# A change to a kernel

A Trainium2 kernel in raw Bass. Each change is traced through the code before it is run; then its result is given, and at the end why.

## The inputs

From the reference program:

~~~python
kernel_name = 'mk_xattn_ffn_d1_seqx_r8_9e6e47'
~~~

The reference program's inputs, by name, type and shape:

~~~text
x: float32 [16, 128, 256]
fside_S2_0: float32 [128]
ctx_2048: float32 [16, 128, 256]
L0_xattn_k: float32 [16, 256]
L0_ffn_Wg: float32 [16, 256]
L0_ffn_W1: float32 [16, 176, 256]
L0_ffn_W3: float32 [16, 176, 256]
L0_ffn_W2: float32 [16, 256, 176]
L0_ffn_Ws1: float32 [352, 256]
L0_ffn_Ws3: float32 [352, 256]
L0_ffn_Ws2: float32 [256, 352]
~~~

## The kernel

This version passes the check below. Parts that the changes do not touch are left out, as marked.

~~~python
from contextlib import ExitStack
import numpy as np
import concourse.bass as bass
from concourse import mybir
ALU = mybir.AluOpType
ACT = mybir.ActivationFunctionType
AX_X = mybir.AxisListType.X
F32 = mybir.dt.float32
BF16 = mybir.dt.bfloat16
I32 = mybir.dt.int32
U32 = mybir.dt.uint32
P = 128
B, D, L = 16, 128, 256
H, C = 16, 8
HH = H // 2
UNITS = B * D // P
LB = L // P
KV = HH * P
EPS = 1e-5
E, TOPK, G = 16, 4, 4
GE = E // G
TOP_G = 2
INTER = 176
HI = INTER // 2
NSH = 2
TOK = B * D
REGION = TOK + P
TILES = TOK * TOPK // P + E
ROW = L + 2 * E
SW = NSH * INTER
CHUNKS = tuple((c, min(P, SW - c)) for c in range(0, SW, P))
GT = 4
GROUPS = UNITS // GT
TB = GT
BATCHES = UNITS // TB
ROUTE0 = 6
# ... lines 37 to 45 stand in the diff
    with ExitStack() as ctx:
        def sb(name, shape, dt=F32):
            return ctx.enter_context(nc.sbuf_tensor(name, shape, dt))
        def sem(name):
            return ctx.enter_context(nc.semaphore(name))
        heads_ps = [ctx.enter_context(nc.psum_tensor(f"heads{i}", [P, 1024], F32)) for i in range(2)]
        bank = [heads_ps[i // 2][:, i % 2 * 512:(i % 2 + 1) * 512] for i in range(4)]
        bank += [ctx.enter_context(nc.psum_tensor(f"bank{i}", [P, 512], F32)) for i in range(4, 8)]
        w13 = sb("w13", [P, E, LB, 2 * INTER])
        ws13 = sb("ws13", [P, LB, 2, SW])
# ... lines 56 to 59 left out
        ctx_rep = sb("ctx_rep", [P, 2, HH, L])
        kv = sb("kv", [P, 2, LB, KV])
        prod = sb("prod", [P, 2, HH // 2, L])
        ctx_n = sb("ctx_n", [P, 2, L])
        ctx_tr = sb("ctx_tr", [P, 2, LB, P])
        v = sb("v", [P, 2, L])
        vc = sb("vc", [P, 2, L])
        skip = sb("skip", [P, 2, L])
        spread = sb("spread", [P, L])
        resid = sb("resid", [P, UNITS, L])
        rows = sb("rows", [P, UNITS, ROW])
        xn_tr_all = sb("xn_tr_all", [P, UNITS, LB, P])
# ... lines 72 to 76 left out
        ident = sb("ident", [P, P])
# ... lines 78 to 81 left out
        before = sb("before", [P, P], BF16)
# ... lines 83 to 88 left out
        io_t = sb("io_t", [1, TILES])
        pad_row = sb("pad_row", [P, 2, ROW])
        top8 = sb("top8", [P, UNITS, 8])
        top_i = sb("top_i", [P, UNITS, 8], U32)
# ... lines 93 to 99 stand in the diff
        wide_rep = ctx_rep[:].rearrange("p q h l -> p (q h l)")
        NE = TB * E
        SMALL = 192
        ROUTING = 18 * NE + SMALL
        tmp = [late[:, 0:ROUTING], late[:, ROUTING:2 * ROUTING], late[:, 0:ROUTING], wide_rep[:, 0:ROUTING]]
        wide_m = kv_flat[0:1, 2048:2048 + TILES * E].rearrange("p (t e) -> p t e", e=E)
        meta = kv_flat[0:1, 2048 + TILES * E:2048 + TILES * (E + 6)].rearrange("p (i t) -> p i t", i=6)
# ... lines 107 to 111 left out
        xg = [carve(ROW) for _ in range(DEPTH)]
        x_tr = [carve(L).rearrange("p (b n) -> p b n", b=LB) for _ in range(2)]
        act1 = [carve(INTER) for _ in range(2)]
        hid = [carve(INTER) for _ in range(2)]
        hid_tr = [carve(2 * P)[0:HI, :].rearrange("p (b n) -> p b n", b=2) for _ in range(2)]
        y_sb = [carve(L) for _ in range(DEPTH)]
        picked = carve(2 * DEPTH).rearrange("p (b i) -> p b i", i=2)
        act_s = [kv_flat[:, 3 * GT * P:4 * GT * P], prod[:, 0, 0:2, :].rearrange("p h l -> p (h l)")]
# ... lines 120 to 134 stand in the diff
        tr_ps = bank[6][:, 0:L].rearrange("p (b n) -> p b n", b=LB)
        xn_ps = bank[7][:, 0:L].rearrange("p (b n) -> p b n", b=LB)
        logit_ps = bank[7][:, 256:256 + E]
        rank_ps = [bank[i][:, at:at + NE].rearrange("p (t e) -> p t e", e=E) for i, at in
                   ((5, 256), (5, 256), (6, 0), (6, NE))]
        count_ps = bank[6][:, 256:256 + UNITS * E].rearrange("p (t e) -> p t e", e=E)
        up_ps = [bank[i][:, 0:2 * INTER] for i in (0, 1)]
        ht_ps = [bank[i][0:HI, 0:2 * P].rearrange("p (b n) -> p b n", b=2) for i in (2, 3)]
        dn_ps = [bank[i][:, 0:L] for i in (4, 5)]
        xt_ps = [bank[i][:, 0:L].rearrange("p (b n) -> p b n", b=LB) for i in (6, 7)]
        wait_taken = sem("wait_taken")
        toep_in = [sem(f"toep_in{n}") for n in range(4)]
        bias_in, wg_in, wsh_in, w_in = sem("bias_in"), sem("wg_in"), sem("wsh_in"), sem("w_in")
        x_in = [sem(f"x_in{n}") for n in range(5)]
        ctr_in, cn_in, cr_in = ([sem(f"{n}{q}") for q in range(2)] for n in ("ctx_tr_in", "ctx_n_in", "ctx_rep_in"))
        const = sem("const")
        skipw_ready, sums_ready = sem("skipw_ready"), sem("sums_ready")
        m1, q1, e1, p1, b1 = sem("mean1"), sem("square1"), sem("vareps1"), sem("rstd1"), sem("shift1")
        v_ready, vc_ready, vt_ps = sem("v_ready"), sem("vc_ready"), sem("vt_ps")
        kv_ready = sem("kv_ready")
        conv_done, prod_ready, even_done, sum_done = sem("conv_done"), sem("prod_ready"), sem("even_done"), sem("sum_done")
        g_done, skip_ready, xa_ready, resid_ready = sem("g_done"), sem("skip_ready"), sem("xa_ready"), sem("resid_ready")
        m2, q2, e2, p2, b2 = sem("mean2"), sem("square2"), sem("vareps2"), sem("rstd2"), sem("shift2")
        row_ready, xt_done, xnt_all = sem("row_ready"), sem("xt_done"), sem("xnt_all")
        logits_done, logits_ready = sem("logits_done"), sem("logits_ready")
        r = sem("route_step")
        counted, pad_ready = sem("counted"), sem("pad_ready")
        mx_sub, exp_done, sel_ready, rank_done, slots_ready, map_ready = (
            sem("mx_sub"), sem("exp_done"), sem("sel_ready"), sem("rank_done"), sem("slots_ready"), sem("map_ready"))
        scattered, padded = sem("scattered"), sem("padded")
        s_up, s_silu, s_hid, s_down = sem("shared_up"), sem("shared_silu"), sem("shared_hid"), sem("shared_down")
        rows_in = [sem(f"rows_in{b}") for b in range(DEPTH)]
        xtr_ps, xtr_ready, up_done, silu_done, hid_ready, ht_done, htr_ready, dn_done = (
# ... lines 168 to 178 stand in the diff
            part = v[:, q, :]
            return bass.AP(part.tensor, part.offset + P - 1, [list(part.ap[0]), [P, LB], [-1, P]])
        def at_least(eng, s, n):
            if isinstance(n, int) and n <= 0:
                return
            eng.wait_ge(s, n)
        def part(eng):
            eng.sem_inc(wait_taken, 1)
# ... lines 187 to 199 stand in the diff
            def load_x(lo, hi, landed):
                sp.dma_start(resid[:, lo:hi, :], x_d[lo:hi].rearrange("u p l -> p u l")).then_inc(landed, 16)
            def load_tr(u):
                if u >= 2:
                    sp.wait_ge(kv_ready, u - 1)
                sp.dma_start(ctx_tr[:, u % 2, :, :].rearrange("p b n -> p (b n)"), ctxt_d[u]).then_inc(ctr_in[u % 2], 16)
            def load_n(u):
# ... lines 207 to 209 left out
                sp.dma_start(ctx_n[:, u % 2, :], ctx_d[u]).then_inc(cn_in[u % 2], 16)
            def load_rep(u):
                if u >= 2:
                    sp.wait_ge(prod_ready, (u - 1) * 2)
                src = ctxr_d[u].unsqueeze(1).to_broadcast([2 * C, C, HH * L])
                sp.dma_start(ctx_rep[:, u % 2, :, :].rearrange("p h l -> p (h l)"), src).then_inc(cr_in[u % 2], 16)
            def load_expert(e, landed):
                sp.dma_start(w13[:, bass.ds(e, 1), :, :].rearrange("p a b n -> p (a b n)"),
                             w13_d[:, bass.ds(e, 1), :, :].rearrange("p a b n -> p (a b n)")).then_inc(landed, 16)
                sp.dma_start(w2[:, bass.ds(e, 1), :, :].rearrange("p a b n -> p (a b n)"),
                             w2_d[:, bass.ds(e, 1), :, :].rearrange("p a b n -> p (a b n)")).then_inc(landed, 16)
# ... lines 221 to 236 left out
            for u in range(2, UNITS):
# ... lines 238 to 242 left out
                elif u == 12:
                    sp.dma_start(ws13[:], ws13_d).then_inc(wsh_in, 16)
# ... lines 245 to 250 left out
            with sp.Fori(E - LATE, E) as e:
                load_expert(e, w_in)
            sp.wait_ge(pad_ready, 1)
            with sp.Fori(0, E) as e:
                at = sp.value_load(pad_at[0:1, bass.ds(e, 1)], min_val=0, max_val=E * REGION)
                sp.dma_start(rows_d[bass.ds(at, P)], pad_row[:, 0, :]).then_inc(padded, 16)
            sp.dma_start(rows_d[E * REGION:E * REGION + P], pad_row[:, 1, :]).then_inc(padded, 16)
            sp.wait_ge(map_ready, 1)
# ... lines 259 to 294 stand in the diff
                nc.scalar.activation(spread[:], x, ACT.Identity, scale=-1.0 / L, accum_out=ln[:, u, 0:1]).then_inc(m, 1)
                act.wait_ge(m, u + 1)
                nc.scalar.activation(spread[:], x, ACT.Square, bias=ln[:, u, 0:1], accum_out=ln[:, u, 1:2]
                                     ).then_inc(sq, 1)
                act.wait_ge(sq, u + 1)
                nc.scalar.activation(ln[:, u, 2:3], ln[:, u, 1:2], ACT.Identity, scale=1.0 / L, bias=eps[:]
# ... lines 301 to 307 left out
            def shift1(u):
                act.wait_ge(p1, u + 1)
                nc.scalar.activation(ln1[:, u, 4:5], ln1[:, u, 0:1], ACT.Identity, scale=ln1[:, u, 3:4]).then_inc(b1, 1)
            def shift2(u):
                act.wait_ge(p2, u + 1)
                nc.scalar.activation(ln2[:, u, 4:5], ln2[:, u, 0:1], ACT.Identity, scale=ln2[:, u, 3:4]).then_inc(b2, 1)
            def norm1(u):
# ... lines 315 to 318 left out
                nc.scalar.activation(v_forward(u % 2), resid[:, u, :].rearrange("p (b n) -> p b n", b=LB), ACT.Identity,
                                     bias=ln1[:, u, 4:5], scale=ln1[:, u, 3:4]).then_inc(v_ready, 1)
            def norm2(u):
                act.wait_ge(b2, u + 1)
                nc.scalar.activation(rows[:, u, 0:L], resid[:, u, :], ACT.Identity,
                                     bias=ln2[:, u, 4:5], scale=ln2[:, u, 3:4]).then_inc(row_ready, 1)
            def copy_xn(u):
                act.wait_ge(xt_done, u + 1)
                nc.scalar.activation(xn_tr_all[:, u, :, :], xn_ps, ACT.Copy).then_inc(xnt_all, 1)
            def copy_logits(u):
                act.wait_ge(logits_done, u + 1)
                nc.scalar.activation(logits[:, u, :], logit_ps, ACT.Copy).then_inc(logits_ready, 1)
# ... lines 331 to 356 left out
            def src_tr(w, p):
                if not (isinstance(w, int) and w < 2):
                    act.wait_ge(up_done, w - 1)
                act.wait_ge(xtr_ps, w + 1)
                nc.scalar.activation(x_tr[p], xt_ps[p], ACT.Copy).then_inc(xtr_ready, 1)
            def silu(w, p):
                act.wait_ge(up_done, w + 1)
                if not (isinstance(w, int) and w < 2):
                    act.wait_ge(hid_ready, w - 1)
                nc.scalar.activation(act1[p], up_ps[p][:, 0:INTER], ACT.Silu).then_inc(silu_done, 1)
            def store_y(t, p, b, before):
                act.wait_ge(dn_done, t + 1)
                at_least(act, y_sent[b], before * 16)
                nc.scalar.activation(y_sb[b], dn_ps[p], ACT.Copy).then_inc(y_ready, 1)
            def silu_shared(s):
                rows_c = CHUNKS[s % len(CHUNKS)][1]
# ... lines 373 to 375 left out
                nc.scalar.activation(act_s[s % 2][0:rows_c, :], bank[2 * (s % 2)][0:rows_c, :], ACT.Silu
# ... lines 377 to 392 left out
            nc.scalar.preload_act_table(ACT.Silu)
            for s in range(3, GROUPS * len(CHUNKS)):
                silu_shared(s)
            src_tr(0, 0)
# ... lines 397 to 412 stand in the diff
            def done(ins):
                n[0] += 1
                ins.then_inc(const, 1)
                pool.wait_ge(const, n[0])
            done(nc.gpsimd.memset(neg_half[:], -0.5))
            done(nc.gpsimd.memset(eps[:], EPS))
            done(nc.gpsimd.memset(ident[:], 0.0))
            done(nc.gpsimd.affine_select(out=ident[:], in_=ident[:], compare_op=ALU.not_equal, fill=1.0, base=0,
# ... lines 421 to 447 left out
            def scatter(u, choices):
                pool.wait_ge(slots_ready, u // TB + 1)
                pool.wait_ge(row_ready, u + 1)
                for k in choices:
                    pool.indirect_dma_start(
                        rows_d, bass.IndirectOffsetOnAxis(ap=slot_i[:, u, k:k + 1].bitcast(U32), axis=0),
                        rows[:, u, :], None).then_inc(scattered, 16)
# ... lines 455 to 489 left out
            x_work(UNITS - 1)
            rstd2(UNITS - 1)
            for u in range(UNITS - ROUTE0 - TB, UNITS):
# ... lines 493 to 506 stand in the diff
                dve.wait_ge(ctr_in[u % 2], 16 * (u // 2 + 1))
                dve.wait_ge(vt_ps, u + 1)
                if u >= 2:
                    dve.wait_ge(conv_done, 2 * (u - 1))
                nc.vector.tensor_tensor(
                    kv[:, u % 2, :, :].rearrange("p b (g i j) -> p (b g) i j", i=C, j=C),
                    tr_ps.rearrange("p b (g i) -> p (b g) i", i=C).unsqueeze(3).to_broadcast([P, LB * 2 * HH, C, C]),
                    ctx_tr[:, u % 2, :, :].rearrange("p b (g j) -> p (b g) j", j=C).unsqueeze(2)
                    .to_broadcast([P, LB * 2 * HH, C, C]), ALU.mult).then_inc(kv_ready, 1)
            def product(u, par):
# ... lines 517 to 521 left out
                nc.vector.tensor_tensor(prod[:, par, :, :], y_ps[par], ctx_rep[:, u % 2, par::2, :],
                                        ALU.mult).then_inc(prod_ready, 1)
            def add_x(u):
                dve.wait_ge(sum_done, u + 1)
                nc.vector.tensor_tensor(resid[:, u, :], o_ps, resid[:, u, :], ALU.add).then_inc(xa_ready, 1)
            def skip_term(u):
# ... lines 528 to 530 left out
                nc.vector.tensor_tensor(skip[:, u % 2, :], g_ps, ctx_n[:, u % 2, :], ALU.mult).then_inc(skip_ready, 1)
# ... lines 532 to 538 left out
            def then(ins):
                n[0] += 1
                ins.then_inc(r, 1)
                dve.wait_ge(r, n[0])
            def flat(b, i):
                return tmp[b][:, i * NE:(i + 1) * NE]
            def te(b, i):
                return flat(b, i).rearrange("p (t e) -> p t e", e=E)
            def tgg(b, i):
                return flat(b, i).rearrange("p (t g o) -> p t g o", g=G, o=G)
            def small(b, at, width):
                return tmp[b][:, 10 * NE + at:10 * NE + at + width]
            def onehot(b):
                return tmp[b][:, 10 * NE + SMALL:14 * NE + SMALL].rearrange("p (t k e) -> p t k e", t=TB, k=TOPK)
            def wide(b):
                return tmp[b][:, 14 * NE + SMALL:18 * NE + SMALL]
            def tiles_of(b):
                return slice(b * TB, (b + 1) * TB)
            def less_max(b):
                lg = logits[:, tiles_of(b), :]
                mx = small(b, 0, TB)
                dve.wait_ge(logits_ready, (b + 1) * TB)
# ... lines 561 to 582 left out
            def keep_groups(b):
                rank, top = small(b, 64, TB * G), small(b, 96, TB * G)
# ... lines 585 to 590 left out
            def choose(b):
                for t in range(TB):
                    last = nc.vector.max(top8[:, b * TB + t, :], te(b, 5)[:, t, :])
                then(last)
                for t in range(TB):
                    last = nc.vector.max_index(top_i[:, b * TB + t, :], top8[:, b * TB + t, :], te(b, 5)[:, t, :])
                then(last)
            def choices(b):
                idx_f = small(b, 128, TB * TOPK).rearrange("p (t k) -> p t k", k=TOPK)
                then(nc.vector.tensor_copy(idx_f, top_i[:, tiles_of(b), 0:TOPK]))
                then(nc.vector.tensor_tensor(onehot(b), idx_f.unsqueeze(3).to_broadcast([P, TB, TOPK, E]),
                                             io_e[:].unsqueeze(1).unsqueeze(1).to_broadcast([P, TB, TOPK, E]),
                                             ALU.is_equal))
            def marks(b):
                then(nc.vector.tensor_tensor(te(b, 4), onehot(b)[:, :, 0, :], onehot(b)[:, :, 1, :], ALU.add))
                then(nc.vector.tensor_tensor(te(b, 6), onehot(b)[:, :, 2, :], onehot(b)[:, :, 3, :], ALU.add))
                then(nc.vector.tensor_tensor(te(b, 7), te(b, 4), te(b, 6), ALU.add))
                nc.vector.tensor_copy(sel_bf[:, tiles_of(b), :], te(b, 7)).then_inc(sel_ready, 1)
# ... lines 609 to 617 stand in the diff
            def slot_of_expert(b):
                dve.wait_ge(rank_done, b + 1)
                then(nc.vector.tensor_tensor(te(b, 2), rank_ps[b],
                                             io_reg[:].unsqueeze(1).to_broadcast([P, TB, E]), ALU.add))
            def slots(b):
                wv = wide(b).rearrange("p (t k e) -> p t k e", k=TOPK, e=E)
                then(nc.vector.tensor_tensor(wv, onehot(b), te(b, 2).unsqueeze(2).to_broadcast([P, TB, TOPK, E]),
                                             ALU.mult))
# ... lines 626 to 630 left out
            upto = [meta[:, 1, 0:E], meta[:, 1, E:2 * E]]
            def rows_per_expert():
                dve.wait_ge(counted, 1)
                then(nc.vector.tensor_reduce(cnt, count_ps[0:1].rearrange("p t e -> p e t"), AX_X, ALU.add))
                nc.vector.tensor_tensor(pad_at[:], cnt, io_reg[0:1, :], ALU.add).then_inc(pad_ready, 1)
# ... lines 636 to 651 left out
            def tiles_before():
                then(nc.vector.tensor_tensor(wide_m, wide_m, tiles_e.unsqueeze(1).to_broadcast([1, TILES, E]),
                                             ALU.mult))
            def count_before():
                then(nc.vector.tensor_reduce(meta[:, 3, :], wide_m, AX_X, ALU.add))
            def first_rows():
                then(nc.vector.tensor_tensor(meta[:, 4, :], io_t[:], meta[:, 3, :], ALU.subtract))
                then(nc.vector.tensor_scalar(meta[:, 5, :], meta[:, 2, :], float(REGION), None, ALU.mult))
# ... lines 660 to 671 stand in the diff
                                                    ALU.add, ALU.mult))
                nc.vector.tensor_tensor(tile_e[:], meta[:, 3, :], meta[:, 2, :], ALU.add).then_inc(map_ready, 1)
            for u in range(UNITS):
                b, stage = (u - ROUTE0) // TB, (u - ROUTE0) % TB
# ... lines 676 to 705 left out
            def hidden(t, p, b):
                dve.wait_ge(silu_done, t + 1)
                if not (isinstance(t, int) and t < 2):
                    dve.wait_ge(ht_done, t - 1)
                dve.wait_ge(taken, t + 1)
                nc.vector.scalar_tensor_tensor(hid[p], act1[p], picked[:, b, 0:1], up_ps[p][:, INTER:],
                                               ALU.mult, ALU.mult).then_inc(hid_ready, 1)
            def copy_h(w, p):
                dve.wait_ge(ht_done, w + 1)
                if not (isinstance(w, int) and w < 2):
                    dve.wait_ge(dn_done, w - 1)
                nc.vector.tensor_copy(hid_tr[p], ht_ps[p]).then_inc(htr_ready, 1)
            def hidden_shared(s):
# ... lines 719 to 722 left out
                    dve.wait_ge(s_down, GT * (g - 1))
                nc.vector.tensor_tensor(hid_s[g % 2][0:rows_c, c, :], act_s[s % 2][0:rows_c, :],
                                        bank[2 * (s % 2) + 1][0:rows_c, :], ALU.mult).then_inc(s_hid, 1)
            def add_z(u):
# ... lines 727 to 738 stand in the diff
                nc.vector.tensor_copy(picked[:, b, :].unsqueeze(2),
                                      src[:, L:].rearrange("p (i e) -> p i e", e=E)[:, :, bass.ds(e, 1)]
                                      ).then_inc(taken, 1)
            def place(t, b, before):
                at_least(dve, y_sent[b], before * 16)
                nc.vector.tensor_copy(dest_i[b][:, 0:1], picked[:, b, 1:2]).then_inc(dest_ready, 1)
# ... lines 745 to 787 left out
            add_z(9)
            tiles_before()
            count_before()
            hidden_shared(10)
# ... lines 792 to 798 stand in the diff
            add_z(13)
            add_z(14)
            add_z(15)
            def routed_step(t, b, before):
                take(t, b, before)
                if not (isinstance(t, int) and t == 0):
# ... lines 805 to 822 stand in the diff
                pe.wait_ge(v_ready, u + 1)
                if u >= 1:
                    pe.wait_ge(kv_ready, u)
                for blk in range(LB):
                    last = nc.tensor.transpose(tr_ps[:, blk, :], v[:, u % 2, blk * P:(blk + 1) * P], ident[:])
                last.then_inc(vt_ps, 1)
            def convolve(u, par):
# ... lines 830 to 837 left out
                for i in range(HH // 2):
# ... lines 839 to 841 left out
                    last = nc.tensor.matmul(y_ps[par][:, i, P:], kv[:, q, 1, h * P:(h + 1) * P],
                                            toep[:, q * HH + h, 0:P], start=False, stop=True)
                last.then_inc(conv_done, 1)
            def sums(u, par):
# ... lines 846 to 850 left out
                for c in range(4):
                    last = nc.tensor.matmul(bank[4][32 * c:32 * c + 32, 0:L], sum_i[:, par, :],
                                            prod[:, par, c, :], start=par == 0, stop=par == 1)
                last.then_inc(sum_done if par else even_done, 1)
# ... lines 855 to 861 left out
            def transpose_xn(u):
# ... lines 863 to 866 left out
                for blk in range(LB):
                    last = nc.tensor.transpose(xn_ps[:, blk, :], rows[:, u, blk * P:(blk + 1) * P], ident[:])
                last.then_inc(xt_done, 1)
            def router(u):
# ... lines 871 to 873 left out
                for blk in range(LB):
                    last = nc.tensor.matmul(logit_ps, xn_tr_all[:, u, blk, :], wg[:, blk, :],
                                            start=blk == 0, stop=blk == LB - 1)
                last.then_inc(logits_done, 1)
            def ranks(b):
                lo, hi = b * TB, (b + 1) * TB
                pe.wait_ge(sel_ready, b + 1)
                if b < 2:
                    pe.wait_ge(skip_ready, ROUTE0 + TB * b + 3)
# ... lines 883 to 885 left out
                for t in range(hi - 1):
                    to = max(t + 1, lo)
                    last = nc.tensor.matmul(rank_ps[b][:, to - lo:, :], ones[:],
                                            sel_bf[:, t:t + 1, :].to_broadcast([P, hi - to, E]),
                                            start=False, stop=t == hi - 2)
                last.then_inc(rank_done, 1)
# ... lines 892 to 908 left out
                if u >= 2:
                    router(u - 2)
            expert_of = [pe.alloc_register(f"expert_of{b}") for b in range(DEPTH)]
            def up(t, p, b):
                pe.reg_load(expert_of[b], tile_e[0:1, bass.ds(t, 1)])
                e = pe.snap(expert_of[b], min_val=0, max_val=E - 1)
                if not (isinstance(t, int) and t < 2):
                    pe.wait_ge(hid_ready, t - 1)
                pe.wait_ge(xtr_ready, t + 1)
                for blk in range(LB):
                    last = nc.tensor.matmul(up_ps[p], x_tr[p][:, blk, :],
                                            w13[:, bass.ds(e, 1), blk, :].rearrange("p a n -> p (a n)"),
                                            start=blk == 0, stop=blk == LB - 1)
                last.then_inc(up_done, 1)
            def turn_h(w, p):
                pe.wait_ge(hid_ready, w + 1)
                if not (isinstance(w, int) and w < 2):
                    pe.wait_ge(htr_ready, w - 1)
                for c in range(2):
# ... lines 928 to 936 stand in the diff
                if not (isinstance(t, int) and t < 2):
                    pe.wait_ge(xtr_ready, t - 1)
                for blk in range(LB):
                    last = nc.tensor.transpose(xt_ps[p][:, blk, :], src[:, blk * P:(blk + 1) * P], ident[:])
                last.then_inc(xtr_ps, 1)
            def up_shared(s):
# ... lines 943 to 947 left out
                for w in range(2):
                    for blk in range(LB):
                        last = nc.tensor.matmul(
# ... lines 951 to 953 left out
                last.then_inc(s_up, 1)
            def down_shared(u):
# ... lines 956 to 959 left out
                for c, (_, rows_c) in enumerate(CHUNKS):
                    last = nc.tensor.matmul(dn_ps[u % 2], hid_s[g % 2][0:rows_c, c, i * P:(i + 1) * P],
                                            ws2[0:rows_c, c, :], start=c == 0, stop=c == len(CHUNKS) - 1)
                last.then_inc(s_down, 1)
            def down(t, p, b):
                e = pe.snap(expert_of[b], min_val=0, max_val=E - 1)
                if not (isinstance(t, int) and t < 2):
                    pe.wait_ge(y_ready, t - 1)
                pe.wait_ge(htr_ready, t + 1)
                for c in range(2):
                    last = nc.tensor.matmul(dn_ps[p], hid_tr[p][:, c, :],
                                            w2[:, bass.ds(e, 1), c, :].rearrange("p a n -> p (a n)"),
                                            start=c == 0, stop=c == 1)
                last.then_inc(dn_done, 1)
            sums(UNITS - 1, 0)
# ... lines 975 to 1003 left out
            for _ in range(KEEP_WARM):
                nc.tensor.transpose(xt_ps[1][:, 0, :], ident[:], ident[:])
            turn_x(0, 0, 0, 0)
            pe.wait_ge(z_added, UNITS)
            def routed_step(t, b, before):
                p = b % 2
# ... lines 1010 to 1033 stand in the diff
    from concourse.bass_utils import run_bass_kernel_spmd
    def tiles(a):
        a = np.asarray(a).reshape(B // 2, 2, 2, HH, C, L).transpose(0, 2, 3, 1, 4, 5)
        return a.reshape(UNITS, P, L)
    ctx_u = tiles(ctx_2048)
    ctx_g = np.asarray(ctx_2048).reshape(B // 2, 2, 2, HH, C, L).transpose(0, 2, 1, 4, 3, 5)
    up_w = np.concatenate([np.asarray(L0_ffn_W1), np.asarray(L0_ffn_W3)], axis=1)
# ... lines 1041 to 1063 left out
~~~

## The check

Each version is built for the chip and then run in the instruction-level simulator with its race detector on. The run must end, and the outputs must be finite and agree with the reference within bounds. A version can fail by a data race, a semaphore race, a deadlock, NaN or inf, wrong values, a read of memory that it has not written, or a refusal by the build. The simulator fills memory that was never written with NaN and refuses most reads of bytes that still belong to an earlier tile. The race detector takes semaphore waits and drains, with what follows from them, as order. Queue order serves between TensorE's matmuls and transposes, except in the row-tile case below; on another engine it does not order a compute instruction's write after an earlier compute instruction's read, whatever the distance. It also counts as data races, when nothing orders them, two engines on one PSUM bank and 32-partition quadrant, reads included; two matmuls from different row tiles of one tiling mode into one bank and quadrant; and two Pool instructions in which different Q7 cores both read or both write the same 16 partitions, the cores being counted from each operand's start partition. A wait on an engine's compute instruction covers its earlier compute instructions. Most reads of SBUF or PSUM bytes last written under another tensor's name are refused, padding included.

## Change 1, to the kernel above

~~~diff
--- before.py
+++ after.py
@@ -37,9 +37,11 @@
 KEEP_WARM = 16
 WARM_UP = 40
 LATE = 4
-PAIRS = (0, 3, 6, 9, 12)
-SINGLES = (2, 5, 8, 11, 14, 15)
 DEPTH = 4
+LIVE = TILES - 1
+RINGED = 64
+LAST = LIVE - RINGED
+PARTS = UNITS // 2
 def build(nc, x_d, ctx_d, ctxt_d, ctxr_d, toep_d, bias_d, wg_d, w13_d, w2_d, ws13_d, ws2_d, out_d):
     rows_d = nc.dram_tensor("rows_scratch", ((E + 1) * REGION, ROW), F32, kind="Internal").ap()
     y_d = nc.dram_tensor("y_scratch", (TOPK * TOK + 2 * E * P, L), F32, kind="Internal").ap()
@@ -93,7 +95,7 @@
         sel_bf = sb("sel_bf", [P, UNITS, E], BF16)
         slot_i = sb("slot_i", [P, UNITS, TOPK], I32)
         tile_e = sb("tile_e", [1, TILES], I32)
-        tile_row = sb("tile_row", [1, TILES + DEPTH], I32)
+        tile_row = sb("tile_row", [1, TILES + TOPK * DEPTH], I32)
         pad_at = sb("pad_at", [1, E], I32)
         kv_flat = kv[:].rearrange("p q b n -> p (q b n)")
         late = w13[:, E - LATE:E, :, :].rearrange("p e b n -> p (e b n)")
@@ -120,15 +122,16 @@
         hid_s = [mem.rearrange("p (c n) -> p c n", c=len(CHUNKS))
                  for mem in (wide_rep[:, 2560:2560 + 3 * GT * P], kv_flat[:, 0:3 * GT * P])]
         dest_i = [sb(f"dest_i{i}", [P, 1], I32) for i in range(DEPTH)]
-        def fin_in_memory(mem, at, n):
-            return mem[:, at:at + n * TOPK * L].rearrange("p (u k l) -> p u k l", u=n, k=TOPK)
-        rep_mem, tr_mem = ctx_rep[:].rearrange("p q h l -> p (q h l)"), xn_tr_all[:].rearrange("p u b n -> p (u b n)")
-        prod_mem, rows_mem = prod[:].rearrange("p g h l -> p (g h l)"), rows[:].rearrange("p u r -> p (u r)")
-        fin2 = [fin_in_memory(mem, at * 2 * TOPK * L, 2)
-                for mem, at in ((rep_mem, 0), (rep_mem, 1), (tr_mem, 0), (tr_mem, 1), (kv_flat, 0))]
-        fin1 = [fin_in_memory(mem, at, 1)[:, 0]
-                for mem, at in ((kv_flat, 2 * TOPK * L), (kv_flat, 3 * TOPK * L), (prod_mem, 0), (prod_mem, TOPK * L),
-                                (rows_mem, DEPTH * ROW), (rows_mem, DEPTH * ROW + TOPK * L))]
+        picked_last = sb("picked_last", [P, LAST, 2])
+        dest_last = sb("dest_last", [P, LAST], I32)
+        up_sb = [skip[:, i, 0:INTER] for i in range(2)]
+        def parts(*mems):
+            return [mem[:, at:at + 2 * L].rearrange("p (u l) -> p u l", u=2)
+                    for mem, n in mems for at in range(0, n * 2 * L, 2 * L)]
+        slot_parts = [parts((wide_rep, PARTS)), parts((xn_tr_all[:].rearrange("p u b n -> p (u b n)"), PARTS)),
+                      parts((kv_flat, PARTS)),
+                      parts((prod[:].rearrange("p g h l -> p (g h l)"), 4), (ws13[:].rearrange("p b w n -> p (b w n)"), 2),
+                            (ctx_n[:].rearrange("p q l -> p (q l)"), 1), (ctx_tr[:].rearrange("p q b n -> p (q b n)"), 1))]
         y_ps = [mem[:, :].rearrange("p (h l) -> p h l", l=L) for mem in heads_ps]
         o_ps = bank[4][:, 0:L]
         g_ps = bank[5][:, 0:L]
@@ -168,11 +171,11 @@
             sem("xtr_ps"), sem("xtr_ready"), sem("up_done"), sem("silu_done"), sem("hid_ready"), sem("ht_done"),
             sem("htr_ready"), sem("dn_done"))
         taken, dest_ready, z_added, y_ready = sem("taken"), sem("dest_ready"), sem("z_added"), sem("y_ready")
-        tail_in = [sem(f"tail_in{b}") for b in range(DEPTH)]
+        last_in, last_taken, last_dest, up_copied = sem("last_in"), sem("last_taken"), sem("last_dest"), sem("up_copied")
         y_sent = [sem(f"y_sent{b}") for b in range(DEPTH)]
-        pair_in, single_in = ([sem(f"{n}_in{i}") for i in range(len(which))]
-                              for n, which in (("pair", PAIRS), ("single", SINGLES)))
-        fa, fb, fo, sum_ps, sum_out = sem("fin_a"), sem("fin_b"), sem("fin_o"), sem("sum_ps"), sem("sum_out")
+        slot_in = [sem(f"slot_in{s}") for s in range(TOPK - 1)]
+        part_in = [sem(f"part_in{i}") for i in range(PARTS)]
+        added, finished = sem("added"), sem("finished")
         out_sent = sem("out_sent")
         block = ctx.enter_context(nc.Block())
         def v_forward(q):
@@ -187,13 +190,13 @@
         def routed(eng, step):
             for t in range(2 * DEPTH):
                 step(t, t % DEPTH, t // DEPTH)
-            with eng.Fori(2, TILES // DEPTH - 1) as it:
+            with eng.Fori(2, RINGED // DEPTH) as it:
                 for b in range(DEPTH):
                     step(it * DEPTH + b, b, it)
-            for b in range(DEPTH):
-                step(TILES - DEPTH + b, b, TILES // DEPTH - 1)
-        def tail_tile(t):
-            return isinstance(t, int) and t > TILES - DEPTH
+        def is_last(t):
+            return isinstance(t, int) and t >= RINGED
+        def has_own_rows(t):
+            return isinstance(t, int) and t > RINGED
         C_IDENT, C_SUM, C_BLOCKS, C_ALL = 4, 5, 8, 19
         @block.sync
         def _(sp):
@@ -259,36 +262,39 @@
             sp.wait_ge(padded, 16 * (E + 1))
             sp.wait_ge(scattered, 16 * UNITS * TOPK)
             def gather(t, b, before):
-                if tail_tile(t):
-                    at = sp.value_load(tile_row[0:1, t:t + 1], min_val=0, max_val=E * REGION)
-                    sp.dma_start(rows[:, b, :], rows_d[bass.ds(at, P)]).then_inc(tail_in[b], 16)
-                    return
                 if not (isinstance(t, int) and t < DEPTH):
                     sp.wait_ge(xtr_ps, t - (DEPTH - 1))
                     sp.wait_ge(taken, t - (DEPTH - 1))
                 at = sp.value_load(tile_row[0:1, bass.ds(t, 1)], min_val=0, max_val=E * REGION)
                 sp.dma_start(xg[b], rows_d[bass.ds(at, P)]).then_inc(rows_in[b], 16)
-            routed(sp, gather)
-            sends = [sp.value_load(tile_row[0:1, TILES + b:TILES + b + 1], min_val=16 * (TOPK * UNITS // DEPTH),
-                                   max_val=16 * (TILES // DEPTH)) for b in range(DEPTH)]
+            def gather_last(j):
+                at = sp.value_load(tile_row[0:1, bass.ds(j + RINGED, 1)], min_val=0, max_val=E * REGION)
+                sp.dma_start(rows[:, bass.ds(j, 1), :].rearrange("p a r -> p (a r)"), rows_d[bass.ds(at, P)]
+                             ).then_inc(last_in, 16)
+            for t in range(2 * DEPTH):
+                gather(t, t % DEPTH, t // DEPTH)
+            with sp.Fori(2, RINGED // DEPTH) as it:
+                for b in range(DEPTH):
+                    gather(it * DEPTH + b, b, it)
+                gather_last(it - 1)
+            gather(RINGED, 0, RINGED // DEPTH)
+            y_v = y_d[0:TOPK * TOK].rearrange("(k u p) l -> k p u l", k=TOPK, p=P)
+            for k in range(TOPK):
+                sends = [sp.value_load(tile_row[0:1, TILES + k * DEPTH + b:TILES + k * DEPTH + b + 1],
+                                       min_val=16 * (UNITS // DEPTH) * (k + 1), max_val=16 * (TILES // DEPTH))
+                         for b in range(DEPTH)]
+                for b in range(DEPTH):
+                    sp.wait_ge(y_sent[b], sends[b])
+                for i in range(PARTS):
+                    landed = part_in[i] if k == TOPK - 1 else slot_in[k]
+                    sp.dma_start(slot_parts[k][i], y_v[k, :, 2 * i:2 * i + 2, :]).then_inc(landed, 16)
+            for i in range(PARTS):
+                sp.wait_ge(finished, i + 1)
+                sp.dma_start(out_d[2 * i:2 * i + 2].rearrange("u p l -> p u l"), resid[:, 2 * i:2 * i + 2, :]
+                             ).then_inc(out_sent, 16)
+            sp.wait_ge(out_sent, 16 * PARTS)
             for b in range(DEPTH):
-                sp.wait_ge(y_sent[b], sends[b])
-            y_v = y_d[0:TOPK * TOK].rearrange("(k n) l -> n k l", k=TOPK)
-            for i, u in enumerate(SINGLES):
-                if i < len(PAIRS):
-                    for w in range(2):
-                        sp.dma_start(fin2[i][:, w], y_v[(PAIRS[i] + w) * P:(PAIRS[i] + w + 1) * P]).then_inc(pair_in[i], 16)
-                sp.dma_start(fin1[i], y_v[u * P:(u + 1) * P]).then_inc(single_in[i], 16)
-            for i, u in enumerate(SINGLES):
-                if i < len(PAIRS):
-                    sp.wait_ge(fo, i + 1)
-                    sp.dma_start(out_d[PAIRS[i]:PAIRS[i] + 2].rearrange("u p l -> p u l"),
-                                 resid[:, PAIRS[i]:PAIRS[i] + 2, :]).then_inc(out_sent, 16)
-                sp.wait_ge(sum_out, i + 1)
-                sp.dma_start(out_d[u], resid[:, u, :]).then_inc(out_sent, 16)
-            sp.wait_ge(out_sent, 16 * (len(PAIRS) + len(SINGLES)))
-            for b in range(DEPTH):
-                sp.wait_ge(y_sent[b], 16 * (TILES // DEPTH))
+                sp.wait_ge(y_sent[b], 16 * ((LIVE - 1 - b) // DEPTH + 1))
         @block.scalar
         def _(act):
             def moments(x, ln, u, m, sq, e):
@@ -397,16 +403,30 @@
             def routed_step(t, b, before):
                 p = b % 2
                 silu(t, p)
-                if not (isinstance(t, int) and t == TILES - 1):
-                    src_tr(t + 1, 1 - p)
+                src_tr(t + 1, 1 - p)
                 if not (isinstance(t, int) and t < 2):
                     store_y(t - 2, p, (b - 2) % DEPTH, before if b >= 2 else before - 1)
+            def copy_up(t, p):
+                act.wait_ge(last_taken, t - RINGED + 1)
+                nc.scalar.activation(up_sb[p], up_ps[p][:, INTER:], ACT.Identity, scale=picked_last[:, t - RINGED, 0:1]
+                                     ).then_inc(up_copied, 1)
+            def copy_h(w, p):
+                act.wait_ge(ht_done, w + 1)
+                act.wait_ge(dn_done, w - 1)
+                nc.scalar.activation(hid_tr[p], ht_ps[p], ACT.Copy).then_inc(htr_ready, 1)
             routed(act, routed_step)
-            store_y(TILES - 2, 0, DEPTH - 2, TILES // DEPTH - 1)
-            store_y(TILES - 1, 1, DEPTH - 1, TILES // DEPTH - 1)
-            for i, u in enumerate(SINGLES):
-                act.wait_ge(sum_ps, i + 1)
-                nc.scalar.activation(resid[:, u, :], bank[6 + i % 2][:, 0:L], ACT.Copy).then_inc(sum_out, 1)
+            for t in range(RINGED, LIVE):
+                p = t % 2
+                silu(t, p)
+                if t + 1 < LIVE:
+                    src_tr(t + 1, 1 - p)
+                copy_up(t, p)
+                if t > RINGED:
+                    copy_h(t - 1, 1 - p)
+                store_y(t - 2, p, (t - 2) % DEPTH, (t - 2) // DEPTH)
+            copy_h(LIVE - 1, (LIVE - 1) % 2)
+            for t in range(LIVE - 2, LIVE):
+                store_y(t, t % 2, t % DEPTH, t // DEPTH)
         @block.gpsimd
         def _(pool):
             n = [0]
@@ -493,14 +513,31 @@
                 scatter(u, range(TOPK))
             def send(t, b):
                 pool.wait_ge(y_ready, t + 1)
-                pool.wait_ge(dest_ready, t + 1)
+                if is_last(t):
+                    pool.wait_ge(last_dest, 1)
+                    dest = dest_last[:, t - RINGED:t - RINGED + 1]
+                else:
+                    pool.wait_ge(dest_ready, t + 1)
+                    dest = dest_i[b][:, 0:1]
                 part(pool)
                 pool.indirect_dma_start(
-                    y_d, bass.IndirectOffsetOnAxis(ap=dest_i[b][:, 0:1].bitcast(U32), axis=0),
+                    y_d, bass.IndirectOffsetOnAxis(ap=dest.bitcast(U32), axis=0),
                     y_sb[b], None).then_inc(y_sent[b], 16)
-            with pool.Fori(0, TILES // DEPTH) as it:
+            def multiply(t, p):
+                pool.wait_ge(silu_done, t + 1)
+                pool.wait_ge(up_copied, t - RINGED + 1)
+                pool.wait_ge(ht_done, t - 1)
+                nc.gpsimd.tensor_tensor(hid[p], act1[p], up_sb[p], ALU.mult).then_inc(hid_ready, 1)
+            with pool.Fori(0, RINGED // DEPTH - 1) as it:
                 for b in range(DEPTH):
                     send(it * DEPTH + b, b)
+            for t in range(RINGED - DEPTH, RINGED - 2):
+                send(t, t % DEPTH)
+            for t in range(RINGED, LIVE):
+                multiply(t, t % 2)
+                send(t - 2, (t - 2) % DEPTH)
+            for t in range(LIVE - 2, LIVE):
+                send(t, t % DEPTH)
         @block.vector
         def _(dve):
             def kv_blocks(u):
@@ -609,9 +646,15 @@
             def places(b):
                 out = rows[:, tiles_of(b), :]
                 then(nc.vector.tensor_tensor(out[:, :, L:L + E], te(b, 7), te(b, 3), ALU.mult))
-                then(nc.vector.scalar_tensor_tensor(te(b, 8), onehot(b)[:, :, 2, :], 2.0, onehot(b)[:, :, 1, :],
-                                                    ALU.mult, ALU.add))
-                then(nc.vector.scalar_tensor_tensor(te(b, 9), onehot(b)[:, :, 3, :], 3.0, te(b, 8), ALU.mult, ALU.add))
+                idx_f, rank = (small(b, at, TB * TOPK).rearrange("p (t k) -> p t k", k=TOPK) for at in (128, 144))
+                below = te(b, 8).rearrange("p t (k j) -> p t k j", k=TOPK)
+                then(nc.vector.tensor_tensor(below, idx_f.unsqueeze(3).to_broadcast([P, TB, TOPK, TOPK]),
+                                             idx_f.unsqueeze(2).to_broadcast([P, TB, TOPK, TOPK]), ALU.is_gt))
+                then(nc.vector.tensor_reduce(rank, below, AX_X, ALU.add))
+                wv = wide(b).rearrange("p (t k e) -> p t k e", k=TOPK, e=E)
+                then(nc.vector.tensor_tensor(wv, onehot(b), rank.unsqueeze(3).to_broadcast([P, TB, TOPK, E]), ALU.mult))
+                then(nc.vector.tensor_reduce(te(b, 9), wide(b).rearrange("p (t k e) -> p t e k", k=TOPK, e=E), AX_X,
+                                             ALU.add))
                 then(nc.vector.scalar_tensor_tensor(out[:, :, L + E:], te(b, 9), float(TOK),
                                                     io_tok[:, tiles_of(b)].unsqueeze(2).to_broadcast([P, TB, E]),
                                                     ALU.mult, ALU.add))
@@ -660,12 +703,15 @@
                 then(nc.vector.scalar_tensor_tensor(meta[:, 3, :], meta[:, 4, :], float(P), meta[:, 5, :],
                                                     ALU.mult, ALU.add))
                 then(nc.vector.tensor_scalar(tile_row[:, 0:TILES], meta[:, 3, :], float(E * REGION), None, ALU.min))
-            def last_send():
-                holds = meta[:, 5, :]
-                then(nc.vector.tensor_tensor(holds, io_t[:], upto[0][:, E - 1:E].to_broadcast([1, TILES]), ALU.is_lt))
-                then(nc.vector.tensor_reduce(meta[:, 4, 0:DEPTH], holds.rearrange("p (j b) -> p b j", b=DEPTH),
-                                             AX_X, ALU.add))
-                then(nc.vector.tensor_scalar(tile_row[:, TILES:], meta[:, 4, 0:DEPTH], 16.0, None, ALU.mult))
+            def last_sends():
+                holds = wide_m.rearrange("p t e -> p (t e)")[:, 0:TOPK * TILES]
+                then(nc.vector.tensor_tensor(holds.rearrange("p (k t) -> p k t", k=TOPK),
+                                             io_t[:].unsqueeze(1).to_broadcast([1, TOPK, TILES]),
+                                             upto[0][:, E - TOPK:].unsqueeze(2).to_broadcast([1, TOPK, TILES]), ALU.is_lt))
+                counts = wide_m.rearrange("p t e -> p (t e)")[:, TOPK * TILES:TOPK * (TILES + DEPTH)]
+                then(nc.vector.tensor_reduce(counts.rearrange("p (k b) -> p k b", k=TOPK),
+                                             holds.rearrange("p (k j b) -> p k b j", k=TOPK, b=DEPTH), AX_X, ALU.add))
+                then(nc.vector.tensor_scalar(tile_row[:, TILES:], counts, 16.0, None, ALU.mult))
             def tile_experts():
                 then(nc.vector.tensor_scalar(meta[:, 5, :], meta[:, 2, :], E - 0.5, None, ALU.is_gt))
                 then(nc.vector.scalar_tensor_tensor(meta[:, 3, :], meta[:, 4, :], float(-E), meta[:, 5, :],
@@ -727,12 +773,8 @@
                 dve.wait_ge(s_down, u + 1)
                 nc.vector.tensor_tensor(resid[:, u, :], dn_ps[u % 2], resid[:, u, :], ALU.add).then_inc(z_added, 1)
             def take(t, b, before):
-                if tail_tile(t):
-                    src = rows[:, b, :]
-                    dve.wait_ge(tail_in[b], 16)
-                else:
-                    src = xg[b]
-                    dve.wait_ge(rows_in[b], before * 16 + 16)
+                src = xg[b]
+                dve.wait_ge(rows_in[b], before * 16 + 16)
                 if not (isinstance(t, int) and t < DEPTH):
                     dve.wait_ge(dest_ready, t + (1 - DEPTH))
                 e = dve.value_load(tile_e[0:1, bass.ds(t, 1)], min_val=0, max_val=E - 1)
@@ -792,7 +834,7 @@
             add_z(10)
             add_z(11)
             first_rows()
-            last_send()
+            last_sends()
             tile_experts()
             hidden_shared(11)
             add_z(12)
@@ -805,18 +847,33 @@
                     copy_h(t - 1, 1 - b % 2)
                 hidden(t, b % 2, b)
                 place(t, b, before)
+            def take_last(j):
+                e = dve.value_load(tile_e[0:1, RINGED + j:RINGED + j + 1], min_val=0, max_val=E - 1)
+                src = rows[:, j, :] if j else xg[0]
+                nc.vector.tensor_copy(picked_last[:, j, :].unsqueeze(2),
+                                      src[:, L:].rearrange("p (i e) -> p i e", e=E)[:, :, bass.ds(e, 1)]
+                                      ).then_inc(last_taken, 1)
             routed(dve, routed_step)
-            copy_h(TILES - 1, 1)
-            for i, u in enumerate(PAIRS):
-                dve.wait_ge(pair_in[i], 32)
-                nc.vector.tensor_tensor(fin2[i][:, :, 0:2, :], fin2[i][:, :, 0:2, :], fin2[i][:, :, 2:4, :], ALU.add
-                                        ).then_inc(fa, 1)
-                dve.wait_ge(fa, i + 1)
-                nc.vector.tensor_tensor(fin2[i][:, :, 0, :], fin2[i][:, :, 0, :], fin2[i][:, :, 1, :], ALU.add
-                                        ).then_inc(fb, 1)
-                dve.wait_ge(fb, i + 1)
-                nc.vector.tensor_tensor(resid[:, u:u + 2, :], fin2[i][:, :, 0, :], resid[:, u:u + 2, :], ALU.add
-                                        ).then_inc(fo, 1)
+            dve.wait_ge(rows_in[0], 16 * (RINGED // DEPTH + 1))
+            dve.wait_ge(last_in, 16 * (LAST - 1))
+            for j in range(3):
+                take_last(j)
+            copy_h(RINGED - 1, 1)
+            for j in range(3, LAST):
+                take_last(j)
+            dve.wait_ge(last_taken, LAST)
+            nc.vector.tensor_copy(dest_last[:], picked_last[:, :, 1]).then_inc(last_dest, 1)
+            for k in range(TOPK):
+                if k < TOPK - 1:
+                    dve.wait_ge(slot_in[k], 16 * PARTS)
+                for i in range(PARTS):
+                    if k == TOPK - 1:
+                        dve.wait_ge(part_in[i], 16)
+                    if k > 0:
+                        dve.wait_ge(added, PARTS * (k - 1) + i + 1)
+                    to = resid[:, 2 * i:2 * i + 2, :]
+                    nc.vector.tensor_tensor(to, to, slot_parts[k][i], ALU.add
+                                            ).then_inc(finished if k == TOPK - 1 else added, 1)
         @block.tensor
         def _(pe):
             def transpose_v(u):
@@ -928,9 +985,9 @@
                     last = nc.tensor.transpose(ht_ps[p][:, c, :], hid[p][:, c * HI:(c + 1) * HI], ident[:])
                 last.then_inc(ht_done, 1)
             def turn_x(t, p, b, before):
-                if tail_tile(t):
-                    src = rows[:, b, :]
-                    pe.wait_ge(tail_in[b], 16)
+                if has_own_rows(t):
+                    src = rows[:, t - RINGED, :]
+                    pe.wait_ge(last_in, 16 * (LAST - 1))
                 else:
                     src = xg[b]
                     pe.wait_ge(rows_in[b], before * 16 + 16)
@@ -1010,24 +1067,16 @@
                 up(t, p, b)
                 if not (isinstance(t, int) and t == 0):
                     turn_h(t - 1, 1 - p)
-                if not (isinstance(t, int) and t == TILES - 1):
+                if not (isinstance(t, int) and t == LIVE - 1):
                     turn_x(t + 1, 1 - p, (b + 1) % DEPTH, before + 1 if b == DEPTH - 1 else before)
                 if not (isinstance(t, int) and t < 2):
                     down(t - 2, p, (b - 2) % DEPTH)
             routed(pe, routed_step)
-            turn_h(TILES - 1, 1)
-            down(TILES - 2, 0, DEPTH - 2)
-            down(TILES - 1, 1, DEPTH - 1)
-            pe.wait_ge(xtr_ready, TILES)
-            for i, u in enumerate(SINGLES):
-                pe.wait_ge(single_in[i], 16)
-                if i >= 2:
-                    pe.wait_ge(sum_out, i - 1)
-                nc.tensor.matmul(bank[6 + i % 2][:, 0:L], ident[:], resid[:, u, :], start=True, stop=False)
-                for k in range(TOPK):
-                    last = nc.tensor.matmul(bank[6 + i % 2][:, 0:L], ident[:], fin1[i][:, k, :],
-                                            start=False, stop=k == TOPK - 1)
-                last.then_inc(sum_ps, 1)
+            for t in range(RINGED, LIVE):
+                routed_step(t, t % DEPTH, t // DEPTH)
+            turn_h(LIVE - 1, (LIVE - 1) % 2)
+            for t in range(LIVE - 2, LIVE):
+                down(t, t % 2, t % DEPTH)
 def kernel(x, fside_S2_0, ctx_2048, L0_xattn_k, L0_ffn_Wg, L0_ffn_W1, L0_ffn_W3, L0_ffn_W2, L0_ffn_Ws1, L0_ffn_Ws3,
            L0_ffn_Ws2):
     import concourse.bacc as bacc
~~~

### Trace

1. Hunks in order.
- Constants: TILES=2048·4/128+16=80, LIVE=79, RINGED=64, LAST=15, PARTS=8; PAIRS and SINGLES go.
- `tile_row` grows to [1,96].
- `picked_last` [P,15,2] and `dest_last` [P,15] are added; `up_sb` lies in `skip`; `slot_parts` lies in ctx_rep, xn_tr_all, kv, prod, ws13, ctx_n and ctx_tr.
- Semaphores: 20 removed, 17 added.
- `routed` now covers t=0..63; the predicates change.
- sync: `gather_last` fills rows[:,1..14]; y is read per slot k; output goes out in 8 parts.
- scalar: `copy_up`, `copy_h` and a tail for t=64..78.
- gpsimd: `multiply` writes hid; the sends are rearranged.
- vector: `places` ranks choices by expert; `last_sends`; `take_last`; `dest_last`; the slot adds.
- tensor: the tail reads rows; the final matmuls go.

2. Does LIVE=79 drop a tile that holds rows? The counts sum to 8192=64·128, and the padding is at most 16·127=2032, under 16·128. So at most 64+15=79 tiles are used. Tile 79 is never needed.

3. `places`: `below`[t,k,j] is idx[k]>idx[j], 4×4=16 values, exactly the e extent of te(b,8). The reduction gives rank 0..3. `wide` times onehot, reduced over k, gives the rank at each chosen expert. `rank` occupies small 144..160, inside 192; each write is followed by `then`. Other users of small or wide sit partly in omitted lines, so nothing is claimed about them.

4. `last_sends`: rank k can only fall in experts up to 12+k, and `upto[0][:, E - TOPK:]` gives columns 12..15. Slots 0..k hold 2048(k+1) rows, hence at least 16(k+1) tiles, at least 4(k+1) per ring place; this agrees with min_val 64(k+1). The scratch uses 4·84=336 of wide_m's 1280 elements, after `count_before` has consumed them. meta[:,4] now stays intact for `tile_experts`. The counts hold.

5. Does `y_sent[b]` at 16n mean the first n sends? `store_y` waits `y_sent[b]` ≥ before·16, so only one send per place is in flight. The final waits are 20,20,20,19 sends, matching tiles 0..78. This agrees with the DMA page's rule of trusting only full multiples.

6. sync gathers: ring t=0..63, then 64 into xg[0] after xtr_ps≥61 and taken≥61. `it`=2..15 gives j=1..14, tiles 65..78, last_in total 14·16=224, which is exactly the waited value. Were rows still in use? `scattered` covers the scatter DMAs, and the last slots depend on logits, later on TensorE than transpose_xn. That overwrite is ordered.

7. slot_parts sizes: 4096 elements each in ctx_rep, xn_tr_all and kv give 8 parts each; the fourth is 4+2+1+1=8, from 2048, 1408, 512 and 512 elements. The old readers of ws13, ctx_n, ctx_tr and prod come before the down matmuls or `place`, and SP waits for sends that follow both. No overlap remains open.

8. `up_sb` and act1 in the tail. copy_up(66) overwrites up_sb[0], read by multiply(64). silu(66) first waited hid_ready≥65, which is multiply(64). up(66) also waits hid_ready≥65, so up_ps[0] is free. GpSimd's operands hid, act1 and up_sb are all in SBUF from partition 0, which is legal.

9. `hid_ready` now has two producers: DVE for 1..64 and GpSimd from 65. Can multiply(64) increment before hidden(63)? It waits `up_copied` ≥1; copy_up(64) waits `last_taken` ≥1; take_last(0) stands after hidden(63) on DVE, and a wait covers earlier instructions of that engine. Ordered, by the line `act.wait_ge(last_taken, t - RINGED + 1)`.

10. `htr_ready` also has two producers: DVE's copy_h(63,1) is the 64th increment, ACT's copy_h(64,0) the 65th. Is the second held behind the first?
DVE order: hidden(63), place(63), waits on rows_in[0] and last_in, take_last(0), (1), (2), copy_h(63,1), take_last(3)...
ACT at t=65: silu(65) needs up_done≥66 and hid_ready≥64. src_tr(66) needs up_done≥65 and xtr_ps≥67. copy_up(65) needs last_taken≥2. copy_h(64) needs ht_done≥65 and dn_done≥63.
last_taken≥2 covers DVE only through take_last(1), which precedes copy_h(63).

11. Follow TensorE for a hidden edge. Step 64: up(64), turn_h(63) (htr_ready≥62), turn_x(65), down(62) (htr_ready≥63). Step 65: up(65), turn_h(64) (hid_ready≥65, htr_ready≥63), turn_x(66), then down(63) with `pe.wait_ge(htr_ready, t + 1)`, that is ≥64. ht_done=65 and xtr_ps=67 both arise before down(63). So everything ACT waits for before copy_h(64) rests on htr_ready≥63, met by DVE's copy_h(62).

12. Can GpSimd supply it? multiply(64) waits silu_done≥65, up_copied≥1 and ht_done≥63. send(62) needs y_ready and dest_ready 63. `last_dest`, which would cover copy_h(63), is first waited at send(64), after multiply(66). ACT's store_y(62) waits dn_done≥63 and y_sent for older sends. None covers copy_h(63).

13. Consequence: with DVE slow in take_last(2), ACT may finish copy_h(64) first and bring htr_ready from 63 to 64. down(63) then starts with hid_tr[1] not yet written for tile 63. The same applies to turn_h(65), which waits ≥64 before overwriting ht_ps[1]. The wait at 64 can be met by either engine's increment.

14. Remaining places. The tail's pe indices end with turn_h(78,0), down(77,1) and down(78,0), matching ACT and GpSimd. DVE adds: each k waits its slot_in=128 or part_in=16, and `added` ≥8(k−1)+i+1 orders the read of resid. No cyclic wait appears: the DVE waits on last_in and rows_in depend only on TensorE reaching tile 60.

15. Forecast: values would probably agree on the usual timing, but the shared counter htr_ready has two unordered producers around the wait for 64. The detector should name this as a semaphore race; the consequent overlap on hid_tr[1] is the same defect seen as data and ranks second. The missing edge is absent on every schedule.

Verdict before the run: it fails with a semaphore race (chance of passing: 10 in 100).

### Result

The version failed with a semaphore race.

~~~text
SemaphoreRace: Activation (I-1326) increments semaphore 175:htr_ready from 64 to 65 and is not ordered after PE (I-5947)'s wait for it >= 64, which can be met by DVE (I-3250) (incremented it to 64) and also by this update: on hardware the wait may pass after either.
~~~

## Trying a fix

Steps 10 to 13 found this: PE's wait for `htr_ready` >= 64 counts DVE's `copy_h(63)`, its 64th increment, while ACT's `copy_h(64)` brings 64 to 65 unordered behind it. ACT must first wait for the count `w`, which at 64 needs all of DVE's increments.

~~~diff
--- before.py
+++ after.py
@@ -414,4 +414,5 @@
                 act.wait_ge(ht_done, w + 1)
                 act.wait_ge(dn_done, w - 1)
+                act.wait_ge(htr_ready, w)
                 nc.scalar.activation(hid_tr[p], ht_ps[p], ACT.Copy).then_inc(htr_ready, 1)
             routed(act, routed_step)
~~~

ACT's first increment now follows DVE's 64th, so PE's wait for 64 can only count DVE's copy. No cycle is seen: `copy_h(63)` needs `ht_done` >= 64, `dn_done` >= 62 and the gathers, none of which needs ACT's `copy_h(64)`. Later waits count ACT's own copies. `hid_ready` is already handed over through `last_taken` and `up_copied`. The remaining risk is a second fault hidden in left-out lines, such as memory shared with `slot_parts`. Chance of passing: 80 in 100.

The patched version passed the check.

The run confirms that ordering ACT's copy of tile 64 after DVE's copy of tile 63 closes the race, and it shows no second fault; the patched version was not run on a chip. It cures the fault and gives up the overlap of those two copies. For `w` above 64 the wait counts ACT's own previous copy, which is more order than this fault needs.

## Why change 1 failed

The deciding rule is that a wait may not be met by either of two unordered increments. An increment beyond the counted ones is safe if it is ordered after the wait, or after the increments that the wait counted. ACT's had neither order.

Before the change, DVE alone incremented `htr_ready`, in the order of its own copies, so each count named one copy.

A chip is exposed too, since by the code the count does not say whose copy finished and the engines are unsynchronized.

The trace in hindsight. The forecast before the first run was right, and by the right cause. Steps 10 to 13 decided it.

Step 14 is false in "depend only on TensorE reaching tile 60": `gather(64)` also waits `taken` ≥61, a DVE count. It closes no cycle, as DVE makes that count earlier. Step 3 misnames a product in "`wide` times onehot": the code multiplies `onehot` by `rank` and writes the result into `wide`, which does not touch the fault.

Step 7's "No overlap remains open" rested on left-out lines, since `carve`'s memory is not printed. The pass of the patched version clears these placements for the checker.

The overlap on `hid_tr[1]` that step 15 ranked second is closed by the same wait: the count of 64 can now come only from DVE's copy. The patched version keeps `hid_ready` shared by DVE and GpSimd, and its pass bears out step 9.

To carry over. When a tail moves a stage to another engine but keeps its semaphore, check at the hand-over count that the new engine's first increment is ordered after the old engine's last one or after the wait for that count; a wait on the old engine covers only what it issued up to the awaited instruction.
